# A change to a kernel

A Trainium2 kernel in raw Bass. Each change is traced through the code before it is run; then its result is given, and at the end why.

## The inputs

From the reference program:

~~~python
kernel_name = 'mk_sandwich_d2_jaxref_r8_e1aa6a'
~~~

The reference program's inputs, by name, type and shape:

~~~text
L0_attn_x: float32 [2, 1024, 512]
L0_attn_w_q: float32 [512, 512]
L0_attn_w_k: float32 [512, 512]
L0_attn_w_v: float32 [512, 512]
L0_attn_w_o: float32 [512, 512]
L0_ffn_gate_w: int32 [1376, 512]
L0_ffn_gate_s: float32 [1376, 1]
L0_ffn_up_w: int32 [1376, 512]
L0_ffn_up_s: float32 [1376, 1]
L0_ffn_down_w: int32 [512, 1376]
L0_ffn_down_s: float32 [512, 1]
L1_attn_Wqkv: float32 [512, 544]
L1_attn_Wo: float32 [512, 512]
L1_ffn_W: float32 [512, 512]
L1_ffn_b: float32 [512]
L1_ffn_A: float32 [8, 512, 16]
L1_ffn_B: float32 [8, 16, 512]
L1_ffn_p_scores: float32 [8]
~~~

## The kernel

This version passes the check below. Parts that the changes do not touch are left out, as marked.

~~~python
from contextlib import ExitStack
import numpy as np
import concourse.bass as bass
from concourse import mybir
F32 = mybir.dt.float32
F32R = mybir.dt.float32r
BF16 = mybir.dt.bfloat16
I32 = mybir.dt.int32
ALU = mybir.AluOpType
ACT = mybir.ActivationFunctionType
AX = mybir.AxisListType
P = 128
BATCH, SEQ, D = 2, 1024, 512
TOK = BATCH * SEQ
NT = TOK // P
DC = D // P
BLK = 512
NB = TOK // BLK
TB = BLK // P
# ... lines 20 to 23 left out
HALF = 512
# ... lines 25 to 31 left out
ER = 128
CLAMP, NORM_EPS = 0.5, 1e-6
# ... lines 34 to 42 left out
        if causal and first >= HALF:
            break
        diagonal = causal and first >= 0
        out.append((first if diagonal else 0, diagonal))
    return out
def settle(engine, passed):
    engine.sem_inc(passed, 1)
def split_product(pe, out, left, right, start, stop):
    pe.matmul(out, left[0], right[0], start=start, stop=False)
# ... lines 52 to 63 stand in the diff
        self.tp = ps(f"tp{tag}", [P, 2, DC, P], F32)
        self.loaded = sems("x_loaded")
        self.summed, self.meaned, self.padded, self.rooted, self.inverted, self.normed = (
            sems(n) for n in ("ln_stats", "ln_mean", "ln_var_eps", "ln_root", "ln_rstd", "ln_out"))
        self.turned, self.high_out, self.ready = sems("xn_turned"), sems("xhT_ready"), sems("xT_ready")
    def parts(self, nb, c, cols=slice(0, BLK)):
        b = nb % self.buffers
        return self.high[:, b, c, cols], self.low[:, b, c, cols]
def load_block(sp, n, x, nb, free=None):
    if nb:
# ... lines 74 to 85 stand in the diff
    dve.wait_ge(n.meaned, TB * (nb + 1))
    dve.tensor_scalar(n.mv[:, :, 1], n.mv[:, :, 1], LN_EPS, None, ALU.add).then_inc(n.padded, 1)
def norm_apply(dve, n, nb):
    dve.wait_ge(n.rooted, nb + 1)
    dve.reciprocal(n.rstd[:, :], n.rstd[:, :]).then_inc(n.inverted, 1)
    dve.wait_ge(n.inverted, nb + 1)
# ... lines 92 to 98 stand in the diff
    norm_apply(dve, n, nb)
def norm_root(act, n, nb):
    act.wait_ge(n.padded, nb + 1)
    act.activation(n.rstd[:, :], n.mv[:, :, 1], ACT.Sqrt).then_inc(n.rooted, 1)
def norm_turn(pe, n, ident, nb, tiles=range(TB)):
    for i in tiles:
        t = TB * nb + i
        pe.wait_ge(n.normed, t + 1)
        if t >= 2:
            pe.wait_ge(n.ready, t - 1)
        for c in range(DC):
            ins = pe.transpose(n.tp[:, i % 2, c, :], n.xn[:, i, c * P:(c + 1) * P], ident[:, :])
        ins.then_inc(n.turned, 1)
def norm_high(act, n, nb):
    for i in range(TB):
        t = TB * nb + i
        act.wait_ge(n.turned, t + 1)
        act.activation(n.high[:, nb % n.buffers, :, i * P:(i + 1) * P], n.tp[:, i % 2, :, :],
                       ACT.Copy).then_inc(n.high_out, 1)
def norm_low(dve, n, nb):
    for i in range(TB):
        t = TB * nb + i
        dve.wait_ge(n.high_out, t + 1)
        cols = slice(i * P, (i + 1) * P)
        dve.tensor_tensor(n.low[:, nb % n.buffers, :, cols], n.tp[:, i % 2, :, :],
                          n.high[:, nb % n.buffers, :, cols].bitcast(F32), ALU.subtract).then_inc(n.ready, 1)
class Weights:
    def __init__(self, sb, sems, tag, aps):
        self.raw, self.high, self.low, self.order = {}, {}, {}, list(aps)
        self.aps = aps
        self.loaded = {k: sems(f"{k}_loaded") for k in aps}
        self.high_out, self.ready = sems("weights_high"), sems("weights_ready")
        for k, ap in aps.items():
            shape = [P, ap.shape[0] // P, ap.shape[1]]
            self.raw[k] = sb(f"{k}_raw{tag}", shape, F32)
            self.high[k], self.low[k] = (sb(f"{k}_{x}{tag}", shape, F32R) for x in ("high", "low"))
# ... lines 135 to 137 left out
    def split_high(self, act, keys):
        for k in keys:
            act.wait_ge(self.loaded[k], 16)
            act.activation(self.high[k][:, :, :], self.raw[k][:, :, :], ACT.Copy).then_inc(self.high_out, 1)
    def split_low(self, dve, keys):
        for k in keys:
            dve.wait_ge(self.high_out, self.order.index(k) + 1)
            dve.tensor_tensor(self.low[k][:, :, :], self.raw[k][:, :, :], self.high[k][:, :, :].bitcast(F32),
                              ALU.subtract).then_inc(self.ready, 1)
    def count(self, k):
        return self.order.index(k) + 1
    def parts(self, k, c, cols):
        return self.high[k][:, c, cols], self.low[k][:, c, cols]
class Residual:
    def __init__(self, sb, sems, tag):
        self.stats = sb(f"ystats{tag}", [P, 6], F32)
        self.mv = sb(f"ymv{tag}", [P, 2], F32)
        self.rstd = sb(f"yrstd{tag}", [P, 1], F32)
        self.yn = sb(f"yn{tag}", [P, 2, D], F32)
        self.summed, self.meaned, self.padded, self.rooted, self.inverted, self.normed, self.added = (
            sems(n) for n in ("y_stats", "y_mean", "y_var_eps", "y_root", "y_rstd", "y_normed", "x_added"))
        self.stored = sems("x_stored")
def residual_vector(dve, r, y, t):
    dve.bn_stats(r.stats[:, :], y).then_inc(r.summed, 1)
    dve.wait_ge(r.summed, t + 1)
    dve.bn_aggr(r.mv[:, :], r.stats[:, :]).then_inc(r.meaned, 1)
    dve.wait_ge(r.meaned, t + 1)
    dve.tensor_scalar(r.mv[:, 1:2], r.mv[:, 1:2], LN_EPS, None, ALU.add).then_inc(r.padded, 1)
    dve.wait_ge(r.rooted, t + 1)
    dve.reciprocal(r.rstd[:, :], r.rstd[:, :]).then_inc(r.inverted, 1)
    dve.wait_ge(r.inverted, t + 1)
    if t >= 2:
        dve.wait_ge(r.added, t - 1)
    dve.tensor_scalar(r.yn[:, t % 2, :], y, r.mv[:, 0:1], r.rstd[:, :], ALU.subtract,
                      ALU.mult).then_inc(r.normed, 1)
def residual_root(act, r, t):
    act.wait_ge(r.padded, t + 1)
    act.activation(r.rstd[:, :], r.mv[:, 1:2], ACT.Sqrt).then_inc(r.rooted, 1)
def residual_add(pool, r, x, t):
    pool.wait_ge(r.normed, t + 1)
    pool.tensor_tensor(x, x, r.yn[:, t % 2, :], ALU.add).then_inc(r.added, 1)
def store_block(sp, r, n, out, nb):
# ... lines 180 to 193 stand in the diff
        self.y = sb(f"y{tag}", [P, buffers, TB, D], F32)
        self.stats = sb(f"ystats{tag}", [P, TB, 6], F32)
        self.mv = sb(f"ymv{tag}", [P, TB, 2], F32)
        self.rstd = sb(f"yrstd{tag}", [P, TB], F32)
        self.buffers = buffers
        self.summed, self.meaned, self.padded, self.rooted, self.inverted, self.normed, self.added = (
            sems(n) for n in ("y_stats", "y_mean", "y_var_eps", "y_root", "y_rstd", "y_normed", "x_added"))
        self.stored = sems("x_stored")
    def tile(self, nb, i):
        return self.y[:, nb % self.buffers, i, :]
def block_residual_stats(dve, r, nb, y_ready):
    for i in range(TB):
        y_ready(i)
        dve.bn_stats(r.stats[:, i, :], r.tile(nb, i)).then_inc(r.summed, 1)
    dve.wait_ge(r.summed, TB * (nb + 1))
    for i in range(TB):
        dve.bn_aggr(r.mv[:, i, :], r.stats[:, i, :]).then_inc(r.meaned, 1)
    dve.wait_ge(r.meaned, TB * (nb + 1))
    dve.tensor_scalar(r.mv[:, :, 1], r.mv[:, :, 1], LN_EPS, None, ALU.add).then_inc(r.padded, 1)
def block_residual_root(act, r, nb):
    act.wait_ge(r.padded, nb + 1)
    act.activation(r.rstd[:, :], r.mv[:, :, 1], ACT.Sqrt).then_inc(r.rooted, 1)
def block_residual_apply(dve, r, nb):
    dve.wait_ge(r.rooted, nb + 1)
    dve.reciprocal(r.rstd[:, :], r.rstd[:, :]).then_inc(r.inverted, 1)
    dve.wait_ge(r.inverted, nb + 1)
    for i in range(TB):
        dve.tensor_scalar(r.tile(nb, i), r.tile(nb, i), r.mv[:, i, 0:1], r.rstd[:, i:i + 1],
                          ALU.subtract, ALU.mult).then_inc(r.normed, 1)
# ... lines 223 to 229 stand in the diff
    splits = [u for u, o in enumerate(outputs) if o[0] == "split"]
    vs = [u for u, o in enumerate(outputs) if o[0] == "v"]
    ns, nv = len(splits), len(vs)
    n = Norm(sb, ps, sems, tag)
    parts = sb(f"parts{tag}", [P, ns, 3, BLK], BF16)
    rest = sb(f"rest{tag}", [P, ns, BLK], F32)
    vout = sb(f"vout{tag}", [P, TB, D if nv == TB else outputs[vs[0]][3]], F32)
    w = Weights(sb, sems, tag, w_aps)
    acc = ps(f"acc_ps{tag}", [P, 6, BLK], F32)
    made = sems("product_made")
# ... lines 240 to 243 left out
    stored = [sems(f"stored{i}") for i in range(3)]
    assert n_out % 3 == 0
    def stores(u, nb):
        return stored[u % 3], 16 * (nb * (n_out // 3) + u // 3 + 1)
# ... lines 248 to 252 left out
    with nc.Block() as block:
        @block.sync
        def _(sp):
            for dst, src in constants:
                sp.dma_start(dst, src).then_inc(const_loaded, 16)
            load_block(sp, n, x, 0)
            w.load(sp)
            load_block(sp, n, x, 1)
            def store(nb, first):
                for u, o in enumerate(outputs):
# ... lines 263 to 272 left out
                    sp.dma_start(o[-1](nb, s), src).then_inc(stored[u % 3], 16)
            for nb in range(NB):
                if nb + 2 < NB:
                    load_block(sp, n, x, nb + 2, (n.normed, TB * (nb + 1)))
# ... lines 277 to 304 left out
        def _(pool):
            with pool.Fori(0, NB) as nb:
                for s, u in enumerate(splits):
# ... lines 308 to 315 left out
                    pool.tensor_tensor(parts[rows, s, 2, :], rest[rows, s, :], parts[rows, s, 1, :],
                                       ALU.subtract).then_inc(low_out, 1)
# ... lines 318 to 321 left out
        def _(act):
            def copies(nb, us, first):
                for u in us:
                    o = outputs[u]
                    act.wait_ge(made, nb * n_out + u + 1)
                    if not first:
                        act.wait_ge(*stores(u, nb - 1))
                    if u in splits:
                        rows = slice(o[3], o[3] + o[4])
                        act.activation(parts[rows, splits.index(u), 0, :], acc[rows, u % 6, :], ACT.Copy,
                                       scale=o[5]).then_inc(hi_out, 1)
                    elif o[4]:
                        act.activation(vout[:, :, :], acc[:, u % 6, 0:TB * o[3]].rearrange(
                            "p (t c) -> p t c", t=TB), ACT.Copy).then_inc(v_out, 1)
                    else:
                        act.activation(vout[:, vs.index(u), :], acc[:, u % 6, :], ACT.Copy).then_inc(v_out, 1)
# ... lines 338 to 349 left out
        def _(pe):
            def products(nb, us, first):
                for u in us:
# ... lines 353 to 359 left out
                    if u in splits:
                        for c in range(DC):
                            ins = split_product(pe, bank, w.parts(o[1], c, slice(o[2], o[2] + P)), n.parts(nb, c),
                                                c == 0, c == DC - 1)
                    else:
                        for k, t in enumerate(range(TB) if o[4] else [vs.index(u)]):
                            for c in range(DC):
                                ins = split_product(pe, bank[:, k * o[3]:(k + 1) * o[3]],
# ... lines 368 to 380 left out
def attention(nc, sb, ps, sems, tag, causal, qparts, kparts, vrows, ot, ident, ident_bf, mask_q, mask_k, fixed_k, bias_q):
# ... lines 382 to 456 left out
    with nc.Block() as block:
# ... lines 458 to 536 left out
        def _(act):
            def body(it, before, last):
                for n, (kind, i, h) in enumerate(takes):
# ... lines 540 to 542 left out
                    if kind == "max":
                        act.wait_ge(m_neg, 2 * it + 1 + i)
                        act.activation(mrow[:, :], st_ps[0:GH * QT, bank_of(n), 0:P],
                                       ACT.Copy).then_inc(st_used, 1)
# ... lines 547 to 553 left out
            act.activation(mrow[:, :], st_ps[0:GH * QT, 2, 0:P], ACT.Copy).then_inc(st_used, 1)
# ... lines 555 to 586 left out
        def _(pe):
            def row_scores(group, buf, n, half, qt, h):
# ... lines 589 to 592 left out
                for a in range(0, width, HALF):
                    b = min(a + HALF, width)
                    masked = causal and b == width
                    ins = pe.matmul(s_ps[:, n % 2, a:b], q, kst[0:top, buf, h % kh, a:b],
                                    start=True, stop=not masked)
                    if masked:
                        ins = pe.matmul(s_ps[:, n % 2, width - P:width], ident_bf[:, :], mask_q[:, :],
                                        start=False, stop=True)
                ins.then_inc(scored, 1)
# ... lines 602 to 605 left out
            def values(it, i):
# ... lines 607 to 613 left out
                for h in range(GH):
                    ins = pe.matmul(o_ps[32 * h:32 * h + 32, first:HALF], vone[:, kt, h % kh, :],
                                    probs[:, (i % ring) * GH + h, first:HALF], start=kt == 0, stop=last)
                ins.then_inc(pv_done, 1)
            def body(it, buf, before):
# ... lines 619 to 621 left out
                for i, (half, kt, first, diagonal) in enumerate(steps):
# ... lines 623 to 626 left out
                    for h in range(GH):
# ... lines 628 to 630 left out
                        ins = pe.matmul(bank[:, first:HALF], kst[0:rows, buf, h % kh, kt * P:(kt + 1) * P],
                                        qst[0:rows, buf, half, h, first:HALF], start=True, stop=not diagonal)
                        if diagonal:
                            ins = pe.matmul(bank[:, first:first + P], ident_bf[:, :], mask_k[:, :],
                                            start=False, stop=True)
                        ins.then_inc(st_made, 1)
# ... lines 637 to 651 left out
            for half in range(2):
                for n, (_, qt, h) in enumerate(row_units[half]):
                    row_scores(0, 0, half * GH * QT + n, half, qt, h)
                if half == 0:
                    turn_max(0, 0, 2)
            run(pe, body)
            values(ITS - 1, n_steps - 1)
def output(nc, sb, ps, sems, tag, x, x_out, ident, ot, wo_ap):
    w = Weights(sb, sems, tag, {"wo": wo_ap})
# ... lines 661 to 668 stand in the diff
    y_ps = ps(f"y_ps{tag}", [P, 2, D], F32)
    x_loaded, turned, inverted, scaled = sems("x_loaded"), sems("o_turned"), sems("sums_inverted"), sems("o_scaled")
    back, high_out, ready, made = sems("o_turned_back"), sems("ohT_ready"), sems("oT_ready"), sems("y_made")
    with nc.Block() as block:
        @block.sync
        def _(sp):
            w.load(sp)
            for nb in range(NB + 1):
                if nb < NB:
                    if nb:
                        sp.wait_ge(x_loaded, 16 * nb)
                    if nb >= 2:
                        sp.wait_ge(r.stored, 16 * (nb - 1))
                    sp.dma_start(xt[:, nb % 2, :, :], x[BLK * nb:BLK * (nb + 1), :].rearrange(
                        "(t p) d -> p t d", p=P)).then_inc(x_loaded, 16)
                if nb:
                    sp.wait_ge(r.added, TB * nb)
                    if nb > 1:
                        sp.wait_ge(r.stored, 16 * (nb - 1))
                    sp.dma_start(x_out[BLK * (nb - 1):BLK * nb, :].rearrange("(t p) d -> p t d", p=P),
                                 xt[:, (nb - 1) % 2, :, :]).then_inc(r.stored, 16)
            sp.wait_ge(r.stored, 16 * NB)
        @block.tensor
        def _(pe):
            def turn(t):
                if t >= 2:
                    pe.wait_ge(scaled, t - 1)
# ... lines 696 to 724 stand in the diff
                if t:
                    dve.wait_ge(back, t)
# ... lines 727 to 754 stand in the diff
        @block.gpsimd
        def _(pool):
            for t in range(NT):
                if t % TB == 0:
                    pool.wait_ge(x_loaded, 16 * (t // TB + 1))
                residual_add(pool, r, xt[:, t // TB % 2, t % TB, :], t)
def gated_ffn(nc, sb, ps, sems, tag, x, x_out, ident, gate_w, gate_s, up_w, up_s, down_w, down_s):
    n, r = Norm(sb, ps, sems, tag, buffers=1), BlockResidual(sb, sems, tag)
    wg, wu = ([sb(f"w{k}_{x_}{tag}", [P, DC, FF], F32R) for x_ in ("high", "low")] for k in "gu")
    wd = [sb(f"wd_{x_}{tag}", [P, FT, D], F32R) for x_ in ("high", "low")]
    sg = sb(f"sg{tag}", [P, FT], F32)
    su = sb(f"su{tag}", [P, FT], F32)
    ds = sb(f"ds{tag}", [P, D], F32)
    silu = sb(f"silu{tag}", [P, BLK], F32)
    h = sb(f"h{tag}", [P, BLK], F32)
    hh = sb(f"hh{tag}", [P, 2, BLK], F32R)
    hl = sb(f"hl{tag}", [P, 2, BLK], F32R)
    g_ps = ps(f"g_ps{tag}", [P, BLK], F32)
    u_ps = ps(f"u_ps{tag}", [P, BLK], F32)
    y_ps = ps(f"y_ps{tag}", [P, TB, D], F32)
    s_loaded, w_high, w_low = sems("scales_loaded"), sems("w_high"), sems("w_low")
    g_made, u_made, silu_out, h_out, hh_out, hl_out, y_made, y_scaled = (sems(k) for k in (
# ... lines 777 to 801 left out
    land = sb(f"land{tag}", [P, 2, 2 * D], I32)
# ... lines 803 to 809 left out
    with nc.Block() as block:
# ... lines 811 to 832 left out
        def _(act):
            def high(which):
                for i in which:
                    act.wait_ge(landed[i % 4], 16 * (i // 4 + 1))
                    act.activation(pieces[i][1], landing(i), ACT.Copy).then_inc(w_high, 1)
# ... lines 838 to 842 left out
            for nb in range(NB):
                for j, k in enumerate(frows):
# ... lines 845 to 848 left out
                    act.activation(silu[0:k, :], g_ps[0:k, :], ACT.Silu, scale=sg[0:k, j:j + 1]).then_inc(silu_out, 1)
# ... lines 850 to 856 left out
                    act.activation(hh[0:k, c % 2, :], h[0:k, :], ACT.Copy).then_inc(hh_out, 1)
# ... lines 858 to 867 left out
        def _(dve):
            def low(which):
                for i in which:
                    dve.wait_ge(w_high, i + 1)
                    dve.tensor_tensor(pieces[i][2], landing(i), pieces[i][1].bitcast(F32),
                                      ALU.subtract).then_inc(w_low, 1)
# ... lines 874 to 879 left out
            for nb in range(NB):
                for j, k in enumerate(frows):
                    c = nb * FT + j
                    dve.wait_ge(u_made, c + 1)
# ... lines 884 to 886 left out
                    dve.scalar_tensor_tensor(out=h[0:k, :], in0=u_ps[0:k, :], scalar=su[0:k, j:j + 1],
                                             in1=silu[0:k, :], op0=ALU.mult, op1=ALU.mult).then_inc(h_out, 1)
                    dve.wait_ge(hh_out, c + 1)
                    dve.tensor_tensor(hl[0:k, c % 2, :], h[0:k, :], hh[0:k, c % 2, :].bitcast(F32),
                                      ALU.subtract).then_inc(hl_out, 1)
# ... lines 892 to 899 left out
                    if nb < NB - 1 and j == 8:
                        norm_apply(dve, n, nb + 1)
                if nb < NB - 1:
                    norm_low(dve, n, nb + 1)
                if nb:
                    dve.wait_ge(r.added, TB * nb)
                for i in range(TB):
                    dve.wait_ge(tile_made, TB * nb + i + 1)
                    dve.tensor_tensor(r.tile(nb, i), y_ps[:, i, :], ds[:, :], ALU.mult).then_inc(y_scaled, 1)
                dve.wait_ge(y_scaled, TB * (nb + 1))
            block_residual_stats(dve, r, NB - 1, lambda i: None)
            block_residual_apply(dve, r, NB - 1)
        @block.tensor
        def _(pe):
            def down(nb, j):
# ... lines 915 to 920 left out
                for i in range(TB):
                    cols = slice(i * P, (i + 1) * P)
                    ins = split_product(pe, y_ps[:, i, :], (hh[0:k, c % 2, cols], hl[0:k, c % 2, cols]),
                                        (wd[0][0:k, j, :], wd[1][0:k, j, :]), j == 0, j == FT - 1)
                    if j == FT - 1:
                        ins.then_inc(tile_made, 1)
                if j < FT - 1:
                    ins.then_inc(y_made, 1)
            norm_turn(pe, n, ident, 0)
            for nb in range(NB):
                pe.wait_ge(n.ready, TB * (nb + 1))
                for j, k in enumerate(frows):
                    c = nb * FT + j
                    for w, bank, old, made in ((wg, g_ps, silu_out, g_made), (wu, u_ps, h_out, u_made)):
# ... lines 935 to 938 left out
                        for d in range(DC):
                            cols = slice(j * P, j * P + k)
                            ins = split_product(pe, bank[0:k, :], (w[0][:, d, cols], w[1][:, d, cols]),
                                                n.parts(nb, d), d == 0, d == DC - 1)
                        ins.then_inc(made, 1)
                    if j == FT - 1 and nb < NB - 1:
                        norm_turn(pe, n, ident, nb + 1, range(0, 2))
                    if j:
                        down(nb, j - 1)
                if nb < NB - 1:
# ... lines 949 to 973 stand in the diff
            load_block(sp, n, x, 0)
            w.load(sp)
# ... lines 976 to 990 stand in the diff
            w.split_high(act, ["a"])
            norm_high(act, n, 0)
# ... lines 993 to 1027 stand in the diff
            w.split_low(dve, ["w", "bm"])
# ... lines 1029 to 1062 stand in the diff
            for nb in range(NB):
                pe.wait_ge(n.ready, TB * (nb + 1))
                if nb:
                    pe.wait_ge(u_scaled, nb)
                else:
                    pe.wait_ge(w.ready, w.count("a"))
                for c in range(DC):
                    ins = split_product(pe, u_ps[:, :], w.parts("a", c, slice(0, ER)), n.parts(nb, c),
                                        c == 0, c == DC - 1)
                ins.then_inc(u_made, 1)
                if nb == 0:
                    pe.wait_ge(w.ready, w.count("bm"))
                for i in range(TB):
                    t = TB * nb + i
                    cols = slice(i * P, (i + 1) * P)
                    if t >= 2:
                        pe.wait_ge(z_out, t - 1)
                    for c in range(DC):
                        ins = split_product(pe, z_ps[:, t % 2, :], n.parts(nb, c, cols),
                                            w.parts("w", c, slice(0, D)), c == 0, c == DC - 1)
# ... lines 1083 to 1089 stand in the diff
                        norm_turn(pe, n, ident, nb + 1)
def build(nc, x, w_q, w_k, w_v, w_o, gate_w, gate_s, up_w, up_s, down_w, down_s, wqkv, wo1, w1, b1, a1, bm1,
          p1, ident_in, ident_bf_in, mask_q_in, mask_k_in, fixed_k, bias_q_in, out, stop=99):
    with ExitStack() as whole:
        xs = [x] + [nc.dram_tensor(f"x{k}", (TOK, D), F32, kind="Internal").ap() for k in range(1, 4)] + [out]
        ident = whole.enter_context(nc.sbuf_tensor("ident", [P, P], F32))
        ident_bf = whole.enter_context(nc.sbuf_tensor("ident_bf", [P, P], BF16))
        mask_q = whole.enter_context(nc.sbuf_tensor("mask_q", [P, P], BF16))
        mask_k = whole.enter_context(nc.sbuf_tensor("mask_k", [P, P], BF16))
# ... lines 1099 to 1121 left out
        def phase():
# ... lines 1123 to 1125 left out
            def sb(name, shape, dt):
                return ctx.enter_context(nc.sbuf_tensor(name, shape, dt))
            def ps(name, shape, dt):
                return ctx.enter_context(nc.psum_tensor(name, shape, dt))
            def sems(name):
                mine.append(nc.alloc_semaphore(f"{name}_{number}"))
                return mine[-1]
# ... lines 1133 to 1136 left out
            return ctx, sb, ps, sems
# ... lines 1138 to 1147 left out
        for layer in range(2):
            ctx, sb, ps, sems = phase()
            with ctx:
                if layer == 0:
                    project(nc, sb, ps, sems, "A", xs[0], ident, {"q": w_q, "k": w_k, "v": w_v}, out0, consts)
                else:
                    project(nc, sb, ps, sems, "F", xs[2], ident, {"qkv": wqkv}, out1)
            if stop <= 4 * layer + 1:
                break
            with ExitStack() as kept:
# ... lines 1158 to 1175 left out
                ctx, sb, ps, sems = phase()
                with ctx:
                    attention(nc, sb, ps, sems, tag, layer == 1, heads_q, heads_k, v_of, ot, ident, ident_bf,
                              mask_q, mask_k, fixed_k, bias_q)
                ctx, sb, ps, sems = phase()
                def o_tile(b, g, q):
                    return oT[:, b * NG + g, q // QT, (q % QT) * P:(q % QT + 1) * P]
                with ctx:
                    output(nc, sb, ps, sems, "CH"[layer], xs[2 * layer], xs[2 * layer + 1], ident, o_tile, (w_o, wo1)[layer])
            if stop <= 4 * layer + 2:
                break
            ctx, sb, ps, sems = phase()
            with ctx:
                if layer == 0:
                    gated_ffn(nc, sb, ps, sems, "D", xs[1], xs[2], ident, gate_w, gate_s, up_w, up_s, down_w, down_s)
                else:
                    adapter_ffn(nc, sb, ps, sems, "I", xs[3], xs[4], ident, w1, b1, a1, bm1, p1)
# ... lines 1193 to 1251 left out
~~~

## The check

Each version is built for the chip and then run in the instruction-level simulator with its race detector on. The run must end, and the outputs must be finite and agree with the reference within bounds. A version can fail by a data race, a semaphore race, a deadlock, NaN or inf, wrong values, a read of memory that it has not written, or a refusal by the build. The simulator fills memory that was never written with NaN and refuses most reads of bytes that still belong to an earlier tile. The race detector takes semaphore waits and drains, with what follows from them, as order. Queue order serves between TensorE's matmuls and transposes, except in the row-tile case below; on another engine it does not order a compute instruction's write after an earlier compute instruction's read, whatever the distance. It also counts as data races, when nothing orders them, two engines on one PSUM bank and 32-partition quadrant, reads included; two matmuls from different row tiles of one tiling mode into one bank and quadrant; and two Pool instructions in which different Q7 cores both read or both write the same 16 partitions, the cores being counted from each operand's start partition. A wait on an engine's compute instruction covers its earlier compute instructions. Most reads of SBUF or PSUM bytes last written under another tensor's name are refused, padding included.

## Change 1, to the kernel above

~~~diff
--- before.py
+++ after.py
@@ -52,12 +52,12 @@
     pe.matmul(out, left[0], right[1], start=False, stop=False)
     return pe.matmul(out, left[1], right[0], start=False, stop=stop)
 class Norm:
-    def __init__(self, sb, ps, sems, tag, buffers=2):
-        self.x = sb(f"x{tag}", [P, 2, TB, D], F32)
+    def __init__(self, sb, ps, sems, tag, buffers=2, blocks=2):
+        self.x = sb(f"x{tag}", [P, blocks, TB, D], F32)
         self.xn = sb(f"xn{tag}", [P, TB, D], F32)
         self.high = sb(f"xhT{tag}", [P, buffers, DC, BLK], F32R)
         self.low = sb(f"xlT{tag}", [P, buffers, DC, BLK], F32R)
-        self.buffers = buffers
+        self.buffers, self.blocks = buffers, blocks
         self.stats = sb(f"stats{tag}", [P, TB, 6], F32)
         self.mv = sb(f"mv{tag}", [P, TB, 2], F32)
         self.rstd = sb(f"rstd{tag}", [P, TB], F32)
@@ -74,12 +74,12 @@
         sp.wait_ge(n.loaded, 16 * nb)
     if free:
         sp.wait_ge(*free)
-    sp.dma_start(n.x[:, nb % 2, :, :], x[BLK * nb:BLK * (nb + 1), :].rearrange("(t p) d -> p t d", p=P)
+    sp.dma_start(n.x[:, nb % n.blocks, :, :], x[BLK * nb:BLK * (nb + 1), :].rearrange("(t p) d -> p t d", p=P)
                  ).then_inc(n.loaded, 16)
 def norm_stats(dve, n, nb):
     dve.wait_ge(n.loaded, 16 * (nb + 1))
     for i in range(TB):
-        dve.bn_stats(n.stats[:, i, :], n.x[:, nb % 2, i, :]).then_inc(n.summed, 1)
+        dve.bn_stats(n.stats[:, i, :], n.x[:, nb % n.blocks, i, :]).then_inc(n.summed, 1)
     dve.wait_ge(n.summed, TB * (nb + 1))
     for i in range(TB):
         dve.bn_aggr(n.mv[:, i, :], n.stats[:, i, :]).then_inc(n.meaned, 1)
@@ -92,7 +92,7 @@
     if nb:
         dve.wait_ge(n.turned, TB * nb)
     for i in range(TB):
-        dve.tensor_scalar(n.xn[:, i, :], n.x[:, nb % 2, i, :], n.mv[:, i, 0:1], n.rstd[:, i:i + 1],
+        dve.tensor_scalar(n.xn[:, i, :], n.x[:, nb % n.blocks, i, :], n.mv[:, i, 0:1], n.rstd[:, i:i + 1],
                           ALU.subtract, ALU.mult).then_inc(n.normed, 1)
 def norm_vector(dve, n, nb):
     norm_stats(dve, n, nb)
@@ -180,14 +180,14 @@
     sp.wait_ge(r.added, TB * (nb + 1))
     if nb:
         sp.wait_ge(r.stored, 16 * nb)
-    sp.dma_start(out[BLK * nb:BLK * (nb + 1), :].rearrange("(t p) d -> p t d", p=P), n.x[:, nb % 2, :, :]
+    sp.dma_start(out[BLK * nb:BLK * (nb + 1), :].rearrange("(t p) d -> p t d", p=P), n.x[:, nb % n.blocks, :, :]
                  ).then_inc(r.stored, 16)
 def store_last(sp, r, n, out):
     nb = NB - 1
     sp.wait_ge(r.stored, 16 * nb)
     for i in range(TB):
         sp.wait_ge(r.added, TB * nb + i + 1)
-        sp.dma_start(out[BLK * nb + P * i:BLK * nb + P * (i + 1), :], n.x[:, nb % 2, i, :]).then_inc(r.stored, 16)
+        sp.dma_start(out[BLK * nb + P * i:BLK * nb + P * (i + 1), :], n.x[:, nb % n.blocks, i, :]).then_inc(r.stored, 16)
     sp.wait_ge(r.stored, 16 * (nb + TB))
 class BlockResidual:
     def __init__(self, sb, sems, tag, buffers=1):
@@ -223,7 +223,7 @@
 def block_residual_add(pool, r, n, nb):
     for i in range(TB):
         pool.wait_ge(r.normed, TB * nb + i + 1)
-        x = n.x[:, nb % 2, i, :]
+        x = n.x[:, nb % n.blocks, i, :]
         pool.tensor_tensor(x, x, r.tile(nb, i), ALU.add).then_inc(r.added, 1)
 def project(nc, sb, ps, sems, tag, x, ident, w_aps, outputs, constants=()):
     n_out = len(outputs)
@@ -661,8 +661,8 @@
     xt = sb(f"xt{tag}", [P, 2, TB, D], F32)
     recip = sb(f"recip{tag}", [P, HEADS], F32)
     on = sb(f"on{tag}", [P, D], F32)
-    onh = sb(f"onhT{tag}", [P, DC, P], F32R)
-    onl = sb(f"onlT{tag}", [P, DC, P], F32R)
+    onh = sb(f"onhT{tag}", [P, 2, DC, P], F32R)
+    onl = sb(f"onlT{tag}", [P, 2, DC, P], F32R)
     r = Residual(sb, sems, tag)
     a_ps = ps(f"a_ps{tag}", [P, 2, NG, P], F32)
     b_ps = ps(f"b_ps{tag}", [P, 2, DC, P], F32)
@@ -696,29 +696,36 @@
                 for g in range(NG):
                     ins = pe.transpose(a_ps[:, t % 2, g, :], ot(t // (SEQ // P), g, t % (SEQ // P)), ident[:, :])
                 ins.then_inc(turned, 1)
-            turn(0)
-            for t in range(NT):
+            def turn_back(t):
                 pe.wait_ge(scaled, t + 1)
                 if t >= 2:
                     pe.wait_ge(ready, t - 1)
                 for c in range(DC):
                     ins = pe.transpose(b_ps[:, t % 2, c, :], on[:, c * P:(c + 1) * P], ident[:, :])
                 ins.then_inc(back, 1)
+            turn(0)
+            turn(1)
+            turn_back(0)
+            for t in range(NT):
+                if t < NT - 2:
+                    turn(t + 2)
                 if t < NT - 1:
-                    turn(t + 1)
+                    turn_back(t + 1)
                 if t == 0:
                     pe.wait_ge(w.ready, 1)
                 pe.wait_ge(ready, t + 1)
                 if t >= 2:
                     pe.wait_ge(r.normed, t - 1)
                 for c in range(DC):
-                    ins = split_product(pe, y_ps[:, t % 2, :], (onh[:, c, :], onl[:, c, :]),
+                    ins = split_product(pe, y_ps[:, t % 2, :], (onh[:, t % 2, c, :], onl[:, t % 2, c, :]),
                                         w.parts("wo", c, slice(0, D)), c == 0, c == DC - 1)
                 ins.then_inc(made, 1)
         @block.vector
         def _(dve):
             def scale(t):
                 dve.wait_ge(turned, t + 1)
+                if t:
+                    dve.wait_ge(scaled, t)
                 sums = a_ps[:, t % 2, :, :].rearrange("p g (h c) -> p (g h) c", h=GH)
                 dve.reciprocal(recip[:, :], sums[:, :, HD]).then_inc(inverted, 1)
                 dve.wait_ge(inverted, t + 1)
@@ -727,28 +734,38 @@
                 dve.tensor_tensor(on[:, :].rearrange("p (h c) -> p h c", c=HD), sums[:, :, 0:HD],
                                   recip[:, :].rearrange("p (h a) -> p h a", a=1).broadcast_to([P, HEADS, HD]),
                                   ALU.mult).then_inc(scaled, 1)
+            def low(t):
+                dve.wait_ge(high_out, t + 1)
+                if t >= 2:
+                    dve.wait_ge(made, t - 1)
+                dve.tensor_tensor(onl[:, t % 2, :, :], b_ps[:, t % 2, :, :], onh[:, t % 2, :, :].bitcast(F32),
+                                  ALU.subtract).then_inc(ready, 1)
             scale(0)
             w.split_low(dve, w.order)
+            low(0)
+            scale(1)
             for t in range(NT):
-                dve.wait_ge(high_out, t + 1)
+                if t < NT - 2:
+                    scale(t + 2)
+                if t < NT - 1:
+                    low(t + 1)
                 if t:
                     dve.wait_ge(made, t)
-                dve.tensor_tensor(onl[:, :, :], b_ps[:, t % 2, :, :], onh[:, :, :].bitcast(F32),
-                                  ALU.subtract).then_inc(ready, 1)
-                if t < NT - 1:
-                    scale(t + 1)
-                if t:
                     residual_vector(dve, r, y_ps[:, (t - 1) % 2, :], t - 1)
             dve.wait_ge(made, NT)
             residual_vector(dve, r, y_ps[:, (NT - 1) % 2, :], NT - 1)
         @block.scalar
         def _(act):
+            def high(t):
+                act.wait_ge(back, t + 1)
+                if t >= 2:
+                    act.wait_ge(made, t - 1)
+                act.activation(onh[:, t % 2, :, :], b_ps[:, t % 2, :, :], ACT.Copy).then_inc(high_out, 1)
             w.split_high(act, w.order)
+            high(0)
             for t in range(NT):
-                act.wait_ge(back, t + 1)
-                if t:
-                    act.wait_ge(made, t)
-                act.activation(onh[:, :, :], b_ps[:, t % 2, :, :], ACT.Copy).then_inc(high_out, 1)
+                if t < NT - 1:
+                    high(t + 1)
                 if t:
                     residual_root(act, r, t - 1)
             residual_root(act, r, NT - 1)
@@ -949,25 +966,24 @@
                     norm_turn(pe, n, ident, nb + 1, range(2, TB))
                 down(nb, FT - 1)
 def adapter_ffn(nc, sb, ps, sems, tag, x, out, ident, w_ap, b_ap, a_ap, bm_ap, p_ap):
-    n, r = Norm(sb, ps, sems, tag), Residual(sb, sems, tag)
+    n, r = Norm(sb, ps, sems, tag, blocks=3), BlockResidual(sb, sems, tag, buffers=2)
     w = Weights(sb, sems, tag, {"a": a_ap, "w": w_ap, "bm": bm_ap})
     bias = sb(f"bias{tag}", [P, D], F32)
     scores = sb(f"scores{tag}", [ER, 1], F32)
     uT = sb(f"uT{tag}", [ER, BLK], F32)
     uh = sb(f"uhT{tag}", [ER, 2, BLK], F32R)
     ul = sb(f"ulT{tag}", [ER, 2, BLK], F32R)
-    z = sb(f"z{tag}", [P, 2, D], F32)
-    y = sb(f"y{tag}", [P, 2, D], F32)
+    m = sb(f"m{tag}", [P, 2, TB, D], F32)
     square = sb(f"square{tag}", [P, 2, D], F32)
-    norms = sb(f"norms{tag}", [P, 2, 2], F32)
-    gamma = sb(f"gamma{tag}", [P, 3], F32)
+    norms = sb(f"norms{tag}", [P, 2, 2, TB], F32)
+    gamma = sb(f"gamma{tag}", [P, 3, TB], F32)
     u_ps = ps(f"u_ps{tag}", [ER, BLK], F32)
     z_ps = ps(f"z_ps{tag}", [P, 2, D], F32)
     m_ps = ps(f"m_ps{tag}", [P, 2, D], F32)
-    c_loaded, u_made, u_scaled, uh_out, u_out, z_made, m_made, z_out = (sems(k) for k in (
-        "bias_loaded", "u_made", "u_scaled", "uh_ready", "uT_ready", "z_made", "m_made", "z_ready"))
-    z_squared, m_squared, roots, g_steps = (sems(k) for k in (
-        "z_squared", "m_squared", "norms_ready", "gamma_steps"))
+    c_loaded, u_made, u_scaled, uh_out, u_out, z_made, m_made, z_out, m_out = (sems(k) for k in (
+        "bias_loaded", "u_made", "u_scaled", "uh_ready", "uT_ready", "z_made", "m_made", "z_ready", "m_ready"))
+    z_squared, m_squared, roots, g_steps, joined = (sems(k) for k in (
+        "z_squared", "m_squared", "norms_ready", "gamma_steps", "y_ready"))
     with nc.Block() as block:
         @block.sync
         def _(sp):
@@ -976,15 +992,16 @@
             sp.dma_start(bias[:, :], b_ap).then_inc(c_loaded, 16)
             sp.dma_start(scores[:, :], p_ap).then_inc(c_loaded, 16)
             load_block(sp, n, x, 1)
-            for nb in range(NB):
+            load_block(sp, n, x, 2)
+            for nb in range(NB - 1):
                 store_block(sp, r, n, out, nb)
-                if nb + 2 < NB:
-                    load_block(sp, n, x, nb + 2, (r.stored, 16 * (nb + 1)))
-            sp.wait_ge(r.stored, 16 * NB)
+                if nb + 3 < NB:
+                    load_block(sp, n, x, nb + 3, (r.stored, 16 * (nb + 1)))
+            store_last(sp, r, n, out)
         @block.gpsimd
         def _(pool):
-            for t in range(NT):
-                residual_add(pool, r, n.x[:, t // TB % 2, t % TB, :], t)
+            for nb in range(NB):
+                block_residual_add(pool, r, n, nb)
         @block.scalar
         def _(act):
             norm_root(act, n, 0)
@@ -993,35 +1010,59 @@
             w.split_high(act, ["w", "bm"])
             act.wait_ge(c_loaded, 16 * 2)
             for nb in range(NB):
-                if nb < NB - 1:
-                    norm_root(act, n, nb + 1)
                 act.wait_ge(u_made, nb + 1)
                 if nb:
                     act.wait_ge(u_out, nb)
                 act.activation(uT[:, :], u_ps[:, :], ACT.Copy, scale=scores[:, 0:1]).then_inc(u_scaled, 1)
                 act.wait_ge(u_scaled, nb + 1)
+                if nb >= 2:
+                    act.wait_ge(m_made, TB * (nb - 1))
                 act.activation(uh[:, nb % 2, :], uT[:, :], ACT.Copy).then_inc(uh_out, 1)
+                if nb < NB - 1:
+                    norm_root(act, n, nb + 1)
+                if nb >= 2:
+                    act.wait_ge(g_steps, 4 * (nb - 1))
                 for i in range(TB):
                     t = TB * nb + i
-                    par = t % 2
                     act.wait_ge(z_out, t + 1)
-                    if t >= 2:
-                        act.wait_ge(g_steps, 5 * (t - 1))
                     if t:
-                        act.wait_ge(roots, t)
-                    act.activation(square[:, 0, :], z[:, par, :], ACT.Square,
-                                   accum_out=norms[:, par, 0:1]).then_inc(z_squared, 1)
+                        act.wait_ge(z_squared, t)
+                    act.activation(square[:, 0, :], r.tile(nb, i), ACT.Square,
+                                   accum_out=norms[:, nb % 2, 0, i:i + 1]).then_inc(z_squared, 1)
                     act.wait_ge(m_made, t + 1)
-                    act.activation(square[:, 1, :], m_ps[:, par, :], ACT.Square,
-                                   accum_out=norms[:, par, 1:2]).then_inc(m_squared, 1)
-                    act.wait_ge(z_squared, t + 1)
-                    act.wait_ge(m_squared, t + 1)
-                    act.activation(norms[:, par, :], norms[:, par, :], ACT.Sqrt).then_inc(roots, 1)
+                    if nb >= 2 and i == 0:
+                        act.wait_ge(joined, TB * (nb - 1))
+                    act.activation(m[:, nb % 2, i, :], m_ps[:, t % 2, :], ACT.Copy).then_inc(m_out, 1)
+                    act.wait_ge(m_out, t + 1)
+                    if t:
+                        act.wait_ge(m_squared, t)
+                    act.activation(square[:, 1, :], m[:, nb % 2, i, :], ACT.Square,
+                                   accum_out=norms[:, nb % 2, 1, i:i + 1]).then_inc(m_squared, 1)
                     if i == 1 and nb < NB - 1:
                         norm_high(act, n, nb + 1)
-                    residual_root(act, r, t)
+                    if i == 1 and nb:
+                        block_residual_root(act, r, nb - 1)
+                act.wait_ge(z_squared, TB * (nb + 1))
+                act.wait_ge(m_squared, TB * (nb + 1))
+                act.activation(norms[:, nb % 2, :, :], norms[:, nb % 2, :, :], ACT.Sqrt).then_inc(roots, 1)
+            block_residual_root(act, r, NB - 1)
         @block.vector
         def _(dve):
+            def join(nb):
+                dve.wait_ge(roots, nb + 1)
+                dve.tensor_scalar(gamma[:, 0, :], norms[:, nb % 2, 1, :], NORM_EPS, None, ALU.add).then_inc(g_steps, 1)
+                dve.wait_ge(g_steps, 4 * nb + 1)
+                dve.reciprocal(gamma[:, 1, :], gamma[:, 0, :]).then_inc(g_steps, 1)
+                dve.wait_ge(g_steps, 4 * nb + 2)
+                dve.scalar_tensor_tensor(out=gamma[:, 2, :], in0=norms[:, nb % 2, 0, :], scalar=CLAMP,
+                                         in1=gamma[:, 1, :], op0=ALU.mult, op1=ALU.mult).then_inc(g_steps, 1)
+                dve.wait_ge(g_steps, 4 * nb + 3)
+                dve.tensor_scalar(gamma[:, 2, :], gamma[:, 2, :], 1.0, None, ALU.min).then_inc(g_steps, 1)
+                dve.wait_ge(g_steps, 4 * nb + 4)
+                for i in range(TB):
+                    dve.scalar_tensor_tensor(out=r.tile(nb, i), in0=m[:, nb % 2, i, :], scalar=gamma[:, 2, i:i + 1],
+                                             in1=r.tile(nb, i), op0=ALU.mult, op1=ALU.add).then_inc(joined, 1)
+                block_residual_stats(dve, r, nb, lambda i: dve.wait_ge(joined, TB * nb + i + 1))
             norm_vector(dve, n, 0)
             w.split_low(dve, ["a"])
             norm_low(dve, n, 0)
@@ -1029,34 +1070,28 @@
             dve.wait_ge(c_loaded, 16 * 2)
             for nb in range(NB):
                 if nb < NB - 1:
-                    norm_vector(dve, n, nb + 1)
+                    norm_stats(dve, n, nb + 1)
                 dve.wait_ge(uh_out, nb + 1)
                 if nb >= 2:
                     dve.wait_ge(m_made, TB * (nb - 1))
                 dve.tensor_tensor(ul[:, nb % 2, :], uT[:, :], uh[:, nb % 2, :].bitcast(F32),
                                   ALU.subtract).then_inc(u_out, 1)
+                if nb < NB - 1:
+                    norm_apply(dve, n, nb + 1)
                 for i in range(TB):
                     t = TB * nb + i
-                    par = t % 2
                     dve.wait_ge(z_made, t + 1)
-                    dve.tensor_tensor(z[:, par, :], z_ps[:, par, :], bias[:, :], ALU.add).then_inc(z_out, 1)
+                    if nb >= 2 and i == 0:
+                        dve.wait_ge(r.added, TB * (nb - 1))
+                    dve.tensor_tensor(r.tile(nb, i), z_ps[:, t % 2, :], bias[:, :], ALU.add).then_inc(z_out, 1)
+                    if i == 0 and nb:
+                        join(nb - 1)
                     if i == 1 and nb < NB - 1:
                         norm_low(dve, n, nb + 1)
-                    dve.wait_ge(roots, t + 1)
-                    dve.tensor_scalar(gamma[:, 0:1], norms[:, par, 1:2], NORM_EPS, None, ALU.add).then_inc(g_steps, 1)
-                    dve.wait_ge(g_steps, 5 * t + 1)
-                    dve.reciprocal(gamma[:, 1:2], gamma[:, 0:1]).then_inc(g_steps, 1)
-                    dve.wait_ge(g_steps, 5 * t + 2)
-                    dve.scalar_tensor_tensor(out=gamma[:, 2:3], in0=norms[:, par, 0:1], scalar=CLAMP,
-                                             in1=gamma[:, 1:2], op0=ALU.mult, op1=ALU.mult).then_inc(g_steps, 1)
-                    dve.wait_ge(g_steps, 5 * t + 3)
-                    dve.tensor_scalar(gamma[:, 2:3], gamma[:, 2:3], 1.0, None, ALU.min).then_inc(g_steps, 1)
-                    dve.wait_ge(g_steps, 5 * t + 4)
-                    dve.wait_ge(m_squared, t + 1)
-                    dve.scalar_tensor_tensor(out=y[:, par, :], in0=m_ps[:, par, :], scalar=gamma[:, 2:3],
-                                             in1=z[:, par, :], op0=ALU.mult, op1=ALU.add).then_inc(g_steps, 1)
-                    dve.wait_ge(g_steps, 5 * t + 5)
-                    residual_vector(dve, r, y[:, par, :], t)
+                    if i == 2 and nb:
+                        block_residual_apply(dve, r, nb - 1)
+            join(NB - 1)
+            block_residual_apply(dve, r, NB - 1)
         @block.tensor
         def _(pe):
             norm_turn(pe, n, ident, 0)
@@ -1083,7 +1118,7 @@
                     ins.then_inc(z_made, 1)
                     pe.wait_ge(u_out, nb + 1)
                     if t >= 2:
-                        pe.wait_ge(g_steps, 5 * (t - 1))
+                        pe.wait_ge(m_out, t - 1)
                     split_product(pe, m_ps[:, t % 2, :], (uh[:, nb % 2, cols], ul[:, nb % 2, cols]),
                                   w.parts("bm", 0, slice(0, D)), True, True).then_inc(m_made, 1)
                     if i == 1 and nb < NB - 1:
~~~

### Trace

1. Hunks in order.
- `Norm` gains `blocks`; `n.x` is indexed by `nb % n.blocks` in load, stats, apply, both stores and `block_residual_add`. The default is 2.
- `output`: `onh` and `onl` get two slots; TensorE gains `turn_back` and turns two tiles ahead; `scale` gains a wait on `scaled`; `low(t)` and `high(t)` run one tile ahead.
- `adapter_ffn`: `blocks=3`, `BlockResidual` with two buffers, new `m`, wider `norms` and `gamma`, new semaphores `m_out` and `joined`.
- Sync there: three loads ahead, then `store_last`. Pool: `block_residual_add`.
- ScalarE there: copies `m_ps` into `m`, one Sqrt per block. VectorE: `join`, with `norm_vector` split in two. TensorE: the `m_ps` wait moves to `m_out`.

Constants: NT = 16, NB = 4, TB = 4, DC = 4.

2. `output`, progress.
TensorE: turn0, turn1, back0; trip 0: turn2 (scaled ≥ 1), back1 (scaled ≥ 2), product0 (ready ≥ 1); trip 1: turn3, back2 (scaled ≥ 3, ready ≥ 1), product1.
VectorE: scale0, low0, scale1 (turned ≥ 2, back ≥ 1); trip 0: scale2 (turned ≥ 3, back ≥ 2), low1; trip 1: scale3 (back ≥ 3), low2 (high_out ≥ 3, made ≥ 1), residual0.
ScalarE: high0; high1; then high2 (made ≥ 1), root0; high3 (back ≥ 4, made ≥ 2), root1.
Can product t, waiting on `r.normed` ≥ t − 1, close a cycle? Residual t − 2 runs in VectorE trip t − 1, behind scale(t + 1) and low(t). scale(t + 1) needs turn(t + 1) and back(t), both issued in TensorE trip t − 1. low(t) needs high(t), which needs back(t) and product(t − 2). Root(t − 2) follows high(t) on ScalarE. All of these precede product t. For t = 2, back2 needs scale2, which needs back1 from trip 0. At the end scale15 runs in trip 13, low15 in trip 14, and residual15 waits for made ≥ 16. No cycle forms.

3. `output`, buffers.
- `on` is single: scale(t) waits for back ≥ t, which is back(t − 1), the previous reader.
- `recip`: the previous reader is the multiply of scale(t − 1), ordered by the new `dve.wait_ge(scaled, t)`.
- `onh` slot t % 2: product(t − 2) is covered by made ≥ t − 1. low(t − 2) also reads it, and back(t) waited for ready ≥ t − 1.
- `b_ps` slot is 4 × 128 × 4 = 2048 bytes, one bank. high(t) and low(t) are ordered by `high_out`; back(t + 2) waits for ready ≥ t + 1.
- `a_ps`: its shape is unchanged and `NG` is left out. Is turn(t + 2) newly concurrent with scale(t + 1)? They use opposite slots. With `on` of width 512 = HEADS × HD, 32-column heads and GH heads in 128 columns, each slot holds NG × 512 bytes; two full banks need NG = 8, which the printed lines suggest without showing.
- `y_ps`: residual(t − 1) now waits on `made` ≥ t directly.

4. `adapter_ffn`, space per partition. x 24 KiB, xn 8, high and low 32, weights a 6, w 24, bm 6, y 16, m 16, uT 2, uh and ul 8, square 4, bias 2: about 148 KiB plus small tensors. The Trainium skill, "SBUF — State Buffer", gives about 208 KiB usable. PSUM is unchanged at 2 + 1 + 2 + 2 = 7 banks.

5. Sync. Loads 0, 1, 2 fill slots 0, 1, 2, each waiting for the one before. Load 3 goes to slot 0 after stored ≥ 16, and store 0 waited for added ≥ 4, which follows `norm_apply(0)` through the whole chain. `store_last` waits for stored ≥ 48, issues four DMAs from slot 0, and waits for 112, the full total, so no partial count can meet it. VectorE needs load 3 at the top of block 2, and add(0) follows apply(0) in block 1, so it arrives.

6. Progress in block 1.
VectorE: stats(2), ul, norm_apply(2), z4, join(0), z5, norm_low(2), z6, apply(0), z7.
ScalarE: uT, uh, norm_root(2), tile 4, tile 5, norm_high(2), root(0), tiles 6 and 7, Sqrt.
norm_apply(2) waits for turned ≥ 8, issued in TensorE block 0. join(0) needs roots ≥ 1 from ScalarE block 0. After tile 5, `norm_turn(2)` holds its third transpose for `n.ready` ≥ 9; norm_low follows z5, norm_high follows tile 5, whose m_made ≥ 6 comes before the turn. apply(0) needs root(0), which needs `padded` from join(0). The `m_ps` wait for t = 6 is m_out ≥ 5, from tile 4. In block 2, z8 waits for added ≥ 4, g_steps ≥ 4 and joined ≥ 4 all come from join(0) and apply(0). The tail join(3), root(3), apply(3) runs in order.

7. Same-engine hazards on VectorE.
- `n.mv` and `n.stats`: stats(2) overwrites what norm_apply(1) read. Between them lies norm_low(1), waiting on high_out, then turned, then normed up to 8. Stats(1) follows norm_low(0) likewise. For stats(3), norm_low(2) serves.
- `gamma` in join(1): the readers in join(0) are covered by the joined waits up to 4 in `block_residual_stats`.
- `r.stats`, `r.mv`: join(1), in block 2 at i = 0, overwrites `r.mv`, read by apply(0). Just before it stands `dve.wait_ge(r.added, TB * (nb - 1))` = 4, and the adds waited for r.normed up to 4. join(2) has added ≥ 8.
- join(3) comes after the loop, and apply(2) ran in block 3 at i = 2. Is bn_aggr(3) ordered after apply(2) reads `r.mv`? This needs its own step.

8. The tail. apply(2) issues four `tensor_scalar` reading `r.mv`, taking r.normed to 12. No wait on normed ≥ 12 or added ≥ 12 follows on VectorE. Then z15 increments z_out to 16. ScalarE waits for z_out ≥ 16, squares, and takes roots to 4. join(3) begins with roots ≥ 4. A wait on an engine's compute instruction covers its earlier compute instructions, so z_out ≥ 16 covers apply(2). The same chain orders root(3) writing `r.rstd`, and the joined and summed waits in join(3) cover it again. The suspicion closes.

9. Cross-engine hazards.
- join writes `r.tile(nb, i)`, which ScalarE's Square read; roots ≥ nb + 1 follows z_squared ≥ 4(nb + 1), and the z writes are covered through z_out.
- `m` slot: first written by the Copy, read after m_out; rewritten after joined ≥ 4(nb − 1).
- `norms` slot: all eight columns are written by `accum_out` before the Sqrt; the rewrite waits for g_steps ≥ 4(nb − 1), four increments per join. The older Sqrt is covered through roots.
- `square`: each half waits on its own count.
- `uT`: uh(nb − 1) and ul(nb − 1) are covered by u_out ≥ nb.
- `n.rstd`: norm_root(nb + 1) waits on padded, issued after norm_apply(nb).
- `m_ps`: only ScalarE reads it now; `z_ps` only VectorE.
- `n.high` slot for block 2 is written after `turned`, which follows block 0's products on TensorE.
- Pool adds use operands starting at partition 0, each core on its own partitions.

10. Operands and values. The new `scalar_tensor_tensor` calls take SBUF inputs starting at partition 0, with a [P, 1] scalar or an immediate. gamma is min(1, 0.5·‖z‖ / (‖m‖ + eps)) and y = gamma·m + z, as before, now per column i. The final store reads slot 3 % 3 = 0, where load 3 and add(3) placed the block.

11. Weighing. No cycle, unordered access or unwritten read was found. The riskiest new access is join(3) overwriting `r.mv` after apply(2); `dve.wait_ge(roots, nb + 1)` closes it through z_out ≥ 16. The unprinted `NG` leaves a small doubt on `a_ps`. The version is expected to pass.

Verdict before the run: it passes the check (chance of passing: 85 in 100).

### Result

The version passed the check.

## Why change 1 passed

A near version deadlocked:

~~~text
DeadlockException: Deadlock detected!
simulate(): machine quiescent with 29 timeline(s) still parked — deadlock:
  core 0 I-15684: parked on SemWait { wait: SyncWait { sync_type: semaphore, id: 116, ant_name: Some("x_added_8"), wait_mode: sem_ge_imm, wait_value: Some(4), wait_reg: None }, receive_overhead_ns: 0 }
  core 0 I-15710: parked on SemWait { wait: SyncWait { sync_type: semaphore, id: 115, ant_name: Some("y_normed_8"), wait_mode: sem_ge_imm, wait_value: Some(1), wait_reg: None }, receive_overhead_ns: 35 }
[cut]
~~~

From that version to this one (the hunks that bear on the fault; 4 others are left out):

~~~diff
--- before.py
+++ after.py
@@ -53,10 +53,10 @@
     return pe.matmul(out, left[1], right[0], start=False, stop=stop)
 class Norm:
-    def __init__(self, sb, ps, sems, tag, buffers=2):
-        self.x = sb(f"x{tag}", [P, 2, TB, D], F32)
+    def __init__(self, sb, ps, sems, tag, buffers=2, blocks=2):
+        self.x = sb(f"x{tag}", [P, blocks, TB, D], F32)
         self.xn = sb(f"xn{tag}", [P, TB, D], F32)
         self.high = sb(f"xhT{tag}", [P, buffers, DC, BLK], F32R)
         self.low = sb(f"xlT{tag}", [P, buffers, DC, BLK], F32R)
-        self.buffers = buffers
+        self.buffers, self.blocks = buffers, blocks
         self.stats = sb(f"stats{tag}", [P, TB, 6], F32)
         self.mv = sb(f"mv{tag}", [P, TB, 2], F32)
@@ -75,10 +75,10 @@
     if free:
         sp.wait_ge(*free)
-    sp.dma_start(n.x[:, nb % 2, :, :], x[BLK * nb:BLK * (nb + 1), :].rearrange("(t p) d -> p t d", p=P)
+    sp.dma_start(n.x[:, nb % n.blocks, :, :], x[BLK * nb:BLK * (nb + 1), :].rearrange("(t p) d -> p t d", p=P)
                  ).then_inc(n.loaded, 16)
 def norm_stats(dve, n, nb):
     dve.wait_ge(n.loaded, 16 * (nb + 1))
     for i in range(TB):
-        dve.bn_stats(n.stats[:, i, :], n.x[:, nb % 2, i, :]).then_inc(n.summed, 1)
+        dve.bn_stats(n.stats[:, i, :], n.x[:, nb % n.blocks, i, :]).then_inc(n.summed, 1)
     dve.wait_ge(n.summed, TB * (nb + 1))
     for i in range(TB):
@@ -967,5 +967,5 @@
                 down(nb, FT - 1)
 def adapter_ffn(nc, sb, ps, sems, tag, x, out, ident, w_ap, b_ap, a_ap, bm_ap, p_ap):
-    n, r = Norm(sb, ps, sems, tag), BlockResidual(sb, sems, tag, buffers=2)
+    n, r = Norm(sb, ps, sems, tag, blocks=3), BlockResidual(sb, sems, tag, buffers=2)
     w = Weights(sb, sems, tag, {"a": a_ap, "w": w_ap, "bm": bm_ap})
     bias = sb(f"bias{tag}", [P, D], F32)
@@ -993,8 +993,9 @@
             sp.dma_start(scores[:, :], p_ap).then_inc(c_loaded, 16)
             load_block(sp, n, x, 1)
+            load_block(sp, n, x, 2)
             for nb in range(NB - 1):
                 store_block(sp, r, n, out, nb)
-                if nb + 2 < NB:
-                    load_block(sp, n, x, nb + 2, (r.stored, 16 * (nb + 1)))
+                if nb + 3 < NB:
+                    load_block(sp, n, x, nb + 3, (r.stored, 16 * (nb + 1)))
             store_last(sp, r, n, out)
         @block.gpsimd
~~~

The tightest place is the slot count of `n.x` in `adapter_ffn`. The change moves the residual of block 0 late: `block_residual_apply(dve, r, nb - 1)` runs at `i == 2` of block 1. VectorE opens block 1 with `norm_stats(dve, n, nb + 1)`, which waits for `n.loaded` ≥ 48, the load of block 2.

In the near version that load reuses slot 0 behind `(r.stored, 16 * (nb + 1))`. Store 0 waits for `r.added` ≥ 4, the first Pool add waits for `r.normed` ≥ 1, and that increment comes from apply(0), which stands behind `norm_stats` on VectorE's queue. The message shows two links of this cycle: I-15684 parked on `x_added_8` for 4, likely `store_block`, and I-15710 parked on `y_normed_8` for 1, likely the first add. The VectorE link is not printed; it follows from the code.

The rule comes from the code: a load that waits for a slot must not be needed ahead of the instruction that frees the slot. `blocks=3` with `load_block(sp, n, x, 2)` keeps it, since load 2 waits only for load 1. Load 3 waits for store 0, but is first needed at the top of block 2, after apply(0). The passing kernel held with two slots because each tile's `residual_vector` ran inside its own block.

On a chip. No chip run of this version is shown, and a pass in the simulator leaves that open.

The trace in hindsight. Step 5 decided it: three loads fill three slots, and load 3 is needed only after apply(0) of block 1. Step 6 confirmed progress through that block.

In step 6, "norm_apply(2) waits for turned ≥ 8" is right.

Step 3 rested on a guess, NG = 8, for two banks per `a_ps` slot. The pass settles the `a_ps` doubt for the race detector, and the tail order of step 8 as well.

To carry over. When the step that frees an input slot moves into the next block's loop, follow the chain load, store, add, apply by hand and check that no instruction ahead of that step on its engine waits for the load that needs the slot.
